# A change to a kernel

A Trainium2 kernel in raw Bass. Each change is traced through the code before it is run; then its result is given, and at the end why.

## The inputs

From the reference program:

~~~python
kernel_name = 'mk_xattn_seq_d2_seqx_r8_72f5ce'
~~~

The reference program's inputs, by name, type and shape:

~~~text
x: float32 [64, 128, 160]
ctx_768: float32 [64, 120, 96]
L0_xattn_n1_g: float32 [160]
L0_xattn_n1_b: float32 [160]
L0_xattn_q1: float32 [160, 160]
L0_xattn_k1: float32 [160, 160]
L0_xattn_v1: float32 [160, 160]
L0_xattn_o1_w: float32 [160, 160]
L0_xattn_o1_b: float32 [160]
L0_xattn_n2_g: float32 [160]
L0_xattn_n2_b: float32 [160]
L0_xattn_q2: float32 [160, 160]
L0_xattn_k2: float32 [96, 160]
L0_xattn_v2: float32 [96, 160]
L0_xattn_o2_w: float32 [160, 160]
L0_xattn_o2_b: float32 [160]
L0_xattn_n3_g: float32 [160]
L0_xattn_n3_b: float32 [160]
L0_xattn_ff_w1: float32 [160, 1280]
L0_xattn_ff_b1: float32 [1280]
L0_xattn_ff_w2: float32 [640, 160]
L0_xattn_ff_b2: float32 [160]
L1_xattn_Wq: float32 [160, 160]
L1_xattn_Wk: float32 [96, 160]
L1_xattn_Wv: float32 [96, 160]
L1_xattn_Wq_ca: float32 [4, 160]
L1_xattn_Wk_ca: float32 [96, 160]
L1_xattn_Wv_ca: float32 [96, 160]
L1_xattn_Wout: float32 [160, 160]
L1_xattn_b_out: float32 [160]
~~~

## The kernel

This version passes the check below. Parts that the changes do not touch are left out, as marked.

~~~python
import concourse.bass as bass
from concourse import mybir
from contextlib import ExitStack
F32 = mybir.dt.float32
F32R = mybir.dt.float32r
BF16 = mybir.dt.bfloat16
ALU = mybir.AluOpType
ACT = mybir.ActivationFunctionType
AX = mybir.AxisListType
B, N, D = 64, 128, 160
NC_, C = 120, 96
H, DH = 20, 8
D0, D1 = 128, 32
GROUPS = H // 4
# ... lines 15 to 17 left out
HL, DL = 8, 20
CA = 4
NE = NC_ - CA
LA, LB = 100, 60
LO = 32
# ... lines 23 to 27 left out
class Memory:
    def __init__(self, nc, ctx):
        def sb(name, shape, dt=F32):
            return ctx.enter_context(nc.sbuf_tensor(name, shape, dt))
        self.held = ctx.enter_context(nc.semaphore("held"))
        self.X = sb("X", [N, B, D])
# ... lines 34 to 39 left out
        self.ident = sb("ident", [128, 128])
        self.identb = sb("identb", [128, 128], BF16)
        self.sel = sb("sel", [128, H, 128], BF16)
        self.quad = sb("quad", [128, 4])
        self.ones = sb("ones", [128, 4, 32])
        self.one32 = sb("one32", [128, 32])
        self.NM = sb("NM", [128, 128], BF16)
        self.NMT = sb("NMT", [128, 128], BF16)
        self.negmax = sb("negmax", [128, H])
# ... lines 49 to 56 left out
        self.rec = sb("rec", [128, 2, 256])
        self.aT = sb("aT", [128, 256])
        self.ctxT = sb("ctxT", [C, 2, NC_])
        self.ps = [ctx.enter_context(nc.psum_tensor(f"bank{i}", [128, 512], F32)) for i in range(8)]
def setup(nc, ctx, M, d):
    sem = lambda n: ctx.enter_context(nc.semaphore(n))
    x_loaded = [sem(f"x_loaded{k}") for k in range(8)]
    vectors_loaded, zeroed, placed, stats_done, means_done = (
        sem(n) for n in ("vectors_loaded", "zeroed", "placed", "stats_done0", "means_done0"))
    block = ctx.enter_context(nc.Block())
    @block.sync
    def _(sp):
        for k in range(8):
            sp.dma_start(M.X[:, 8 * k:8 * k + 8, :], d["x"][8 * k:8 * k + 8].rearrange("b n d -> n b d"))\
              .then_inc(x_loaded[k], 16)
    @block.scalar
    def _(act):
        names = ["n1_g", "n1_b", "n2_g", "n2_b", "n3_g", "n3_b"]
        for k, n in enumerate(names):
            act.dma_start(M.LN[:, k, :], d["L0_xattn_" + n].partition_broadcast(N)).then_inc(vectors_loaded, 16)
        names = ["L0_xattn_o1_b", "L0_xattn_o2_b", "L0_xattn_ff_b2", "L1_xattn_b_out"]
        for k, n in enumerate(names):
            act.dma_start(M.BIAS[:, k, :], d[n].partition_broadcast(N)).then_inc(vectors_loaded, 16)
        act.wait_ge(vectors_loaded, 160)
    @block.gpsimd
    def _(pool):
        pool.memset(M.ident[:, :], 0.0).then_inc(zeroed, 1)
        pool.memset(M.sel[:, :, :], 0.0).then_inc(zeroed, 1)
        pool.memset(M.ones[:, :, :], 0.0).then_inc(zeroed, 1)
        pool.memset(M.one32[:, :], 1.0).then_inc(zeroed, 1)
        pool.memset(M.quad[:, :], 1.0).then_inc(zeroed, 1)
        pool.memset(M.NM[:, :], 0.0).then_inc(zeroed, 1)
# ... lines 89 to 92 left out
        pool.affine_select(out=M.sel[:, :, :], in_=M.sel[:, :, :], compare_op=ALU.not_equal, fill=1.0, base=0,
                           pattern=[[-1, H], [0, 128]], channel_multiplier=1).then_inc(placed, 1)
        pool.wait_ge(placed, 2)
        pool.affine_select(out=M.sel[:, :, :], in_=M.sel[:, :, :], compare_op=ALU.not_equal, fill=1.0, base=-LO,
                           pattern=[[-1, H], [0, 128]], channel_multiplier=1).then_inc(placed, 1)
# ... lines 98 to 102 left out
        for i in range(4):
            pool.memset(M.ones[:, i, DH * i:DH * i + DH], 1.0).then_inc(placed, 1)
        pool.tensor_copy(M.identb[:, :], M.ident[:, :]).then_inc(placed, 1)
        pool.wait_ge(placed, 10)
    @block.vector
    def _(dve):
        for k in range(8):
            dve.wait_ge(x_loaded[k], 16)
            with dve.Fori(8 * k, 8 * k + 8) as b:
                row_statistics(dve, M, b, b, stats_done, means_done)
def row_statistics(dve, M, b, done, stats_done, means_done):
    hold(dve, M)
    dve.bn_stats(M.stats[:, :], M.X[:, b, :]).then_inc(stats_done, 1)
# ... lines 116 to 129 left out
def normalise(pool, M, j, u, ln, step, h_free):
    base = NORM_STEPS * j + 3
    h, hs, X = M.h[:, u, :], M.hs[:, u], M.X[:, j, :]
    h_free(pool, j)
    hold(pool, M)
    pool.tensor_tensor(M.xc[:, :], X, M.MV[:, j, 0:1].broadcast_to([N, D]), ALU.subtract).then_inc(step, 1)
    pool.wait_ge(step, base + 1)
    hold(pool, M)
    pool.tensor_tensor(h, M.xc[:, :], M.RSTD[:, bass.ds(j, 1)].broadcast_to([N, D]), ALU.mult).then_inc(step, 1)
    pool.wait_ge(step, base + 2)
    pool.tensor_tensor(M.xc[:, :], h, M.LN[:, ln, :], ALU.mult).then_inc(step, 1)
# ... lines 141 to 147 left out
    high = hs[:, 0:1, :].bitcast(F32).broadcast_to([N, 2, D1])
    pool.tensor_tensor(hs[:, 1::2, :], tail, high, ALU.subtract).then_inc(step, 1)
def stack_weight(dve, raw, out, n, done, base):
    dve.tensor_copy(out[:, :], raw[:, :]).then_inc(done, 1)
    dve.wait_ge(done, base + 1)
    dve.tensor_tensor(out[64:128, :], raw[64:128, :], out[64:128, :].bitcast(F32), ALU.subtract).then_inc(done, 1)
    dve.wait_ge(done, base + 2)
def attention(nc, ctx, M, d, cross):
    tag = "c" if cross else "s"
    nk = NC_ if cross else N
    wname = "2" if cross else "1"
    ctx = ctx.enter_context(ExitStack())
    def sb(name, shape, dt=F32):
        return ctx.enter_context(nc.sbuf_tensor(f"{name}_{tag}", shape, dt))
    def sem(name):
        return ctx.enter_context(nc.semaphore(f"{name}_{tag}"))
    nq = D if cross else 3 * D
    wq0, wq_raw, wqs = sb("wq0", [D0, nq]), sb("wq_raw", [128, nq]), sb("wqs", [128, nq], F32R)
    wkv = sb("wkv", [C, 2 * D])
# ... lines 167 to 173 stand in the diff
    blocks_ready = sem("blocks_ready")
    ctx_loaded = [sem("ctx_loaded0"), sem("ctx_loaded1")]
    norm_step, h_used = sem("norm_step"), sem("h_used")
# ... lines 177 to 192 stand in the diff
        with eng.Fori(1, (B - 2) // 2) as half:
            for u in range(2):
                stage(2 * half + u, u, True, True)
        stage(B - 2, 0, False, True)
        stage(B - 1, 1, False, False)
    block = ctx.enter_context(nc.Block())
    @block.sync
    def _(sp):
        q, o = d[f"L0_xattn_q{wname}"], d[f"L0_xattn_o{wname}_w"]
        k, vv = d[f"L0_xattn_k{wname}"], d[f"L0_xattn_v{wname}"]
        loads = [(wo0[:, :], o[0:D0]), (wo1[:, :], o[D0:D])]
        for n, w in enumerate([q] if cross else [q, k, vv]):
            loads.append((wq0[:, n * D:n * D + D], w[0:D0]))
            loads += [(wq_raw[32 * r:32 * r + 32, n * D:n * D + D], w[D0:D]) for r in range(4)]
        if cross:
            loads += [(wkv[:, 0:D], k), (wkv[:, D:2 * D], vv)]
        for to, src in loads:
            sp.dma_start(to, src).then_inc(w_loaded, 16)
        if cross:
            for u in range(2):
                sp.dma_start(M.ctxT[:, u, :], d["ctxT"][u]).then_inc(ctx_loaded[u], 16)
            with sp.Fori(0, (B - 2) // 2) as half:
                for u in range(2):
                    sp.wait_ge(qkv_done, 2 * half + u + 1)
                    sp.dma_start(M.ctxT[:, u, :], d["ctxT"][2 * half + u + 2]).then_inc(ctx_loaded[u], 16)
    n_loads = 2 + 5 * (1 if cross else 3) + (2 if cross else 0)
# ... lines 219 to 225 stand in the diff
            if isinstance(j, int) and j < 2:
                return
            pool.wait_ge(h_used, j - 1)
# ... lines 229 to 240 stand in the diff
                pool.wait_ge(pv_done, 5 * (j - 1))
            hold(pool, M)
            to = bass.AP(vpad, u * H * 32, [[2 * H * 32, nk], [128, GROUPS], [32 + DH, 4], [1, DH]])
            pool.tensor_copy(to, v[0:nk, :].rearrange("p (g i e) -> p g i e", g=GROUPS, e=DH)).then_inc(v_ready, 1)
        def add_bias(j):
            pool.wait_ge(norm_step, NORM_STEPS * (j + 1) + 3)
            hold(pool, M)
            pool.tensor_tensor(M.X[:, j, :], M.X[:, j, :], M.BIAS[:, int(cross), :], ALU.add)\
                .then_inc(bias_added, 1)
# ... lines 250 to 256 stand in the diff
        place_blocks(0, 0)
        ahead(2, 0)
        place_v(1, 1)
        place_blocks(1, 1)
        ahead(3, 1)
        with pool.Fori(1, (B - 2) // 2) as half:
            for u in range(2):
                place_v(2 * half + u, u)
                place_blocks(2 * half + u, u)
                ahead(2 * half + u + 2, u)
        place_v(B - 2, 0)
        place_blocks(B - 2, 0)
        place_v(B - 1, 1)
        place_blocks(B - 1, 1)
    @block.scalar
    def _(act):
        def copy_hT(j):
            act.wait_ge(h_used, j + 1)
            if not (isinstance(j, int) and j < 1):
                act.wait_ge(qkv_done, j)
            act.activation(M.hT[:, :], TR[:, 0:128], ACT.Copy).then_inc(hT_ready, 1)
            act.activation(M.hsT[:, :], TR[:, 128:256], ACT.Copy).then_inc(hT_ready, 1)
        def high_halves(j):
            act.wait_ge(qkv_done, j + 1)
            if not (isinstance(j, int) and j < 1):
                act.wait_ge(turned, 3 * j)
                act.wait_ge(v_ready, j)
            q4 = QKV[:, 0:D].rearrange("p (n d) -> p n d", d=DH).unsqueeze(2).broadcast_to([N, H, 2, DH])
            k4 = QKV[0:nk, D:2 * D].rearrange("p (n d) -> p n d", d=DH).unsqueeze(2).broadcast_to([nk, H, 2, DH])
# ... lines 286 to 323 stand in the diff
            q4 = QKV[:, 0:D].rearrange("p (n d) -> p n d", d=DH).unsqueeze(2).broadcast_to([N, H, 2, DH])
            k4 = QKV[0:nk, D:2 * D].rearrange("p (n d) -> p n d", d=DH).unsqueeze(2).broadcast_to([nk, H, 2, DH])
            qh = split_stack(qs[:, :], slice(0, 1)).bitcast(F32).broadcast_to([N, H, 2, DH])
            kh = split_stack(ks[0:nk, :], slice(0, 1)).bitcast(F32).broadcast_to([nk, H, 2, DH])
            dve.tensor_tensor(split_stack(qs[:, :], slice(1, None, 2)), q4, qh, ALU.subtract).then_inc(low_ready, 1)
            dve.tensor_tensor(split_stack(ks[0:nk, :], slice(2, 4)), k4, kh, ALU.subtract).then_inc(low_ready, 1)
# ... lines 330 to 336 stand in the diff
            elif part == 1:
                src = TURN[:, :].rearrange("p (g n) -> p g n", g=4)[:, :, 0:nk]
                dve.tensor_copy(kT[:, u, 0:4, 0:nk], src).then_inc(turned_copied, 1)
            else:
                dve.tensor_copy(qT[:, u, 4, :], TURN[:, 0:128])
# ... lines 342 to 368 stand in the diff
            dve.tensor_tensor(M.X[:, i, :], QKV[:, 0:D], M.X[:, i, :], ALU.add).then_inc(x_ready, 1)
            dve.wait_ge(x_ready, i + 1)
            row_statistics(dve, M, i, i, stats_done, means_done)
        low_halves(0)
        for part in range(3):
            copy_turned(0, 0, part)
        low_halves(1)
        for part in range(3):
# ... lines 377 to 393 stand in the diff
            divide(i)
        pipeline(dve, stage)
        residual(B - 1)
    @block.tensor
    def _(pe):
        def turn_h(j, u):
# ... lines 400 to 405 stand in the diff
        def project(j, u):
            pe.wait_ge(hT_ready, 2 * (j + 1))
            if cross:
                pe.wait_ge(ctx_loaded[u], 16 * ((j - u) // 2 + 1) if isinstance(j, int) else ctx_count(j, u))
            if not (isinstance(j, int) and j < 1):
                pe.wait_ge(low_ready, 2 * j)
            if not (isinstance(j, int) and j < 3):
                pe.wait_ge(x_ready, j - 2)
            pe.matmul(QKV[:, 0:nq], M.hT[:, :], wq0[:, :], start=True, stop=False)
            last = pe.matmul(QKV[:, 0:nq], M.hsT[:, :], wqs[:, :], start=False, stop=True)
            if cross:
                last = pe.matmul(QKV[0:NC_, D:3 * D], M.ctxT[:, u, :], wkv[:, :], start=True, stop=True)
            last.then_inc(qkv_done, 1)
        def ctx_count(j, u):
            return 8 * j + (16 - 8 * u)
        def turn_stack(j, part):
            pe.wait_ge(low_ready, 2 * (j + 1))
            if part > 0 or not (isinstance(j, int) and j < 1):
                pe.wait_ge(turned_copied, 3 * j + part)
            blocks = [[(qs, g, g) for g in range(4)], [(ks, g, g) for g in range(4)], [(qs, 4, 0), (ks, 4, 1)]][part]
            for src, g, at in blocks:
                rows = N if src is qs else nk
                last = pe.transpose(TURN[:, 128 * at:128 * at + rows], src[0:rows, 128 * g:128 * g + 128].bitcast(F32),
                                    M.ident[0:rows, 0:rows])
# ... lines 430 to 439 stand in the diff
                for g in range(4):
                    r = 32 * c
# ... lines 442 to 493 stand in the diff
            project(j, j)
            for part in range(3):
                turn_stack(j, part)
# ... lines 497 to 508 stand in the diff
                    turn_h(i + 2, u)
                if c:
                    weighted(i, u, c - 1)
                if c == 1 and not (isinstance(i, int) and i < 1):
# ... lines 513 to 523 stand in the diff
        pipeline(pe, stage)
        project_out(B - 1, B)
    ctx.close()
def feed_forward(nc, ctx, M, d):
    ctx = ctx.enter_context(ExitStack())
    G, Q = B // 4, 4
    def sb(name, shape, dt=F32):
        return ctx.enter_context(nc.sbuf_tensor(f"{name}_f", shape, dt))
    def sem(name):
        return ctx.enter_context(nc.semaphore(f"{name}_f"))
    w1, w1_raw, w1s = sb("w1", [D0, 2 * FF]), sb("w1_raw", [128, 2 * FF]), sb("w1s", [128, 2 * FF], F32R)
# ... lines 535 to 537 left out
    w_loaded, w_split, norm_step, h_used, hT_ready, bias_added = (
        sem(n) for n in ("w_loaded", "w_split", "norm_step", "h_used", "hT_ready", "bias_added"))
    up_done, gate_ready, f_ready, down_done, x_ready = (
        sem(n) for n in ("up_done", "gate_ready", "f_ready", "down_done", "x_ready"))
    A, GP, DOWN = M.ps[0:2], M.ps[2:4], M.ps[4:6]
    TR = M.ps[6]
    block = ctx.enter_context(nc.Block())
# ... lines 545 to 555 left out
    def _(sp):
        sp.dma_start(w1[:, :], d["L0_xattn_ff_w1"][0:D0]).then_inc(w_loaded, 16)
        for r in range(4):
            sp.dma_start(w1_raw[32 * r:32 * r + 32, :], d["L0_xattn_ff_w1"][D0:D]).then_inc(w_loaded, 16)
        sp.dma_start(w2[:, :, :], d["L0_xattn_ff_w2"].rearrange("(t p) n -> p t n", p=128)).then_inc(w_loaded, 16)
        sp.dma_start(b1[:, :], d["ff_b1T"]).then_inc(w_loaded, 16)
    @block.gpsimd
    def _(pool):
        reciprocal_deviation(pool, M, norm_step)
        def h_free(pool, j):
            if isinstance(j, int) and j < 2:
                return
            pool.wait_ge(h_used, j - 1)
        def ahead(j, u):
            normalise(pool, M, j, u, 4, norm_step, h_free)
            pool.wait_ge(norm_step, NORM_STEPS * (j + 1) + 3)
            hold(pool, M)
            pool.tensor_tensor(M.X[:, j, :], M.X[:, j, :], M.BIAS[:, 2, :], ALU.add).then_inc(bias_added, 1)
        ahead(0, 0)
        ahead(1, 1)
        with pool.Fori(1, B // 2) as half:
            for u in range(2):
                ahead(2 * half + u, u)
    @block.scalar
    def _(act):
        def copy_hT(k, u, q):
            act.wait_ge(h_used, Q * k + q + 1)
            if q == 0 and not (isinstance(k, int) and k < 2):
                act.wait_ge(up_done, FT * (k - 1))
            act.activation(hT[:, u, N * q:N * q + N], TR[:, 0:128], ACT.Copy).then_inc(hT_ready, 1)
            act.activation(hsT[:, u, N * q:N * q + N], TR[:, 128:256], ACT.Copy).then_inc(hT_ready, 1)
# ... lines 587 to 602 left out
    def _(dve):
        dve.wait_ge(w_loaded, 16 * 7)
        stack_weight(dve, w1_raw, w1s, 2 * FF, w_split, 0)
        def gated(k, u, t):
            dve.wait_ge(gate_ready, FT * k + t + 1)
            if t == 0 and not (isinstance(k, int) and k < 2):
                dve.wait_ge(down_done, Q * (k - 1))
            dve.scalar_tensor_tensor(f[:, u, t, :], A[(u + t) % 2][:, :], b1[:, t:t + 1], gate[:, (u + t) % 2, :],
                                     ALU.add, ALU.mult).then_inc(f_ready, 1)
        def residual(k, q):
            j = Q * k + q
            dve.wait_ge(down_done, j + 1)
            dve.wait_ge(bias_added, j + 1)
            dve.tensor_tensor(M.X[:, j, :], DOWN[q % 2][:, 0:D], M.X[:, j, :], ALU.add).then_inc(x_ready, 1)
        def stage(k, u, up, ahead, down):
            for t in range(FT):
                if up:
                    gated(k, u, t)
                if down and t < Q:
                    residual(k - 1, t)
        pipeline(dve, stage, True)
    @block.tensor
    def _(pe):
        def turn_h(k, q):
            j = Q * k + q
            pe.wait_ge(norm_step, NORM_STEPS * (j + 1) + 3)
            if not (isinstance(j, int) and j < 1):
                pe.wait_ge(hT_ready, 2 * j)
# ... lines 631 to 633 left out
        def up_tile(k, u, t):
            if t == 0:
                pe.wait_ge(hT_ready, 2 * Q * (k + 1))
            if not (isinstance(k, int) and FT * k + t < 2):
                pe.wait_ge(f_ready, FT * k + t - 1)
            for bank, at in ((GP, FF), (A, 0)):
                out, cols = bank[(u + t) % 2][:, :], slice(at + 128 * t, at + 128 * t + 128)
                pe.matmul(out, w1[:, cols], hT[:, u, :], start=True, stop=False)
                last = pe.matmul(out, w1s[:, cols], hsT[:, u, :], start=False, stop=True)
            last.then_inc(up_done, 1)
        def down(k, u, q):
            j = Q * k + q
            pe.wait_ge(f_ready, FT * (k + 1))
            if not (isinstance(j, int) and j < 2):
                pe.wait_ge(x_ready, j - 1)
            for t in range(FT):
                last = pe.matmul(DOWN[q % 2][:, 0:D], f[:, u, t, N * q:N * q + N], w2[:, t, :], start=(t == 0),
# ... lines 651 to 666 left out
def second_block(nc, ctx, M, d, out):
    ctx = ctx.enter_context(ExitStack())
    def sb(name, shape, dt=F32):
        return ctx.enter_context(nc.sbuf_tensor(f"{name}_l", shape, dt))
    def sem(name):
        return ctx.enter_context(nc.semaphore(f"{name}_l"))
# ... lines 673 to 694 left out
        sem(n) for n in ("x1_copied", "xpad_copied", "bias_added", "k2b_ready", "ca32_ready"))
    turned, xT_ready, qk_done, qk_ready, v_done, v_ready, v2_ready, wk2_done, wk2_ready = (
        sem(n) for n in ("turned", "xT_ready", "qk_done", "qk_ready", "v_done", "v_ready", "v2_ready", "wk2_done",
                         "wk2_ready"))
    s_done, s_reduced, nm_ready, nm_turned, nmT_ready = (
        sem(n) for n in ("s_done", "s_reduced", "nm_ready", "nm_turned", "nmT_ready"))
    st_done, p_ready, pv_done, rec_ready, hs1_ready, hs_ready = (
        sem(n) for n in ("st_done", "p_ready", "pv_done", "rec_ready", "hs1_ready", "hs_ready"))
    s2_done, max2_ready, e2_ready, sum2_ready, p2_ready, p2_turned, p2T_ready, ca2_done = (
        sem(n) for n in ("s2_done", "max2_ready", "e2_ready", "sum2_ready", "p2_ready", "p2_turned", "p2T_ready",
                         "ca2_done"))
    aT_ready, out_done, y_ready = sem("aT_ready"), sem("out_done"), sem("y_ready")
    stored = [sem("stored0"), sem("stored1")]
    S, ST = M.ps[0:2], M.ps[2:4]
    PV, PV1, TR, PRJ = M.ps[4:8]
# ... lines 710 to 713 left out
    scale = DL ** -0.5
# ... lines 715 to 726 left out
    block = ctx.enter_context(nc.Block())
    @block.sync
    def _(sp):
# ... lines 730 to 732 left out
        for to, name, r0, r1 in loads:
# ... lines 734 to 760 left out
    def _(pool):
# ... lines 762 to 837 left out
        def copy_nmT(j):
            act.wait_ge(nm_turned, j + 1)
            if not first(j):
                act.wait_ge(st_done, NCH * j)
            act.activation(M.NMT[:, :], TR[:, 0:64].bitcast(BF16), ACT.Copy).then_inc(nmT_ready, 1)
        def exps(i, c):
            act.wait_ge(st_done, NCH * i + c + 1)
            if not first(i):
                act.wait_ge(pv_done, 4 * (i - 1) + c // 2 + 1)
            rows, cols = (N, C) if c < 4 else (NE, N)
            to = M.p[0:rows, c // 2, 256 * (c % 2):256 * (c % 2) + 256]
            act.activation(to.rearrange("p (k n) -> p k n", k=2)[:, :, 0:cols],
                           ST[c % 2][0:rows, 0:256].rearrange("p (k n) -> p k n", k=2)[:, :, 0:cols], ACT.Exp,
                           scale=scale).then_inc(p_ready, 1)
# ... lines 852 to 899 left out
        def split_max(j):
            dve.wait_ge(s_reduced, NCH * (j + 1))
            if not first(j):
                dve.wait_ge(nm_turned, j)
            parts = ((C, 0, 8), (N, 8, 16))
            for rows, a, b in parts:
                dve.tensor_copy(M.NM[0:rows, a:b], M.negmax[0:rows, a:b]).then_inc(nm_ready, 1)
            dve.wait_ge(nm_ready, 4 * j + 2)
            for rows, a, b in parts:
                dve.tensor_tensor(M.NM[0:rows, LO + a:LO + b], M.negmax[0:rows, a:b], M.NM[0:rows, a:b],
                                  ALU.subtract).then_inc(nm_ready, 1)
# ... lines 911 to 985 left out
    def _(pe):
# ... lines 987 to 1000 left out
        def project_qk(j, u):
# ... lines 1002 to 1010 left out
            for s in range(S2):
                last = pe.matmul(PRJ[:, S2 * T2 + NE * s:S2 * T2 + NE * s + NE], wk[:, T2 * s:T2 * s + T2],
# ... lines 1013 to 1019 left out
        def fold_keys(j, u):
            pe.wait_ge(k2b_ready, 2 * (j + 1))
            for s in range(S2):
                out = wk2_ps[:, 32 * s:32 * s + 32]
                pe.matmul(out, wqT_a[:, T2 * s:T2 * s + T2], k2b[:, 0, :], start=True, stop=False)
                last = pe.matmul(out, wqT_b[:, T2 * s:T2 * s + T2], k2b[0:LB, 1, :], start=False, stop=True)
            last.then_inc(wk2_done, 1)
        def scores(j, u, c):
            if not (isinstance(j, int) and NCH * j + c < 2):
                pe.wait_ge(s_reduced, NCH * j + c - 1)
            bank, r = S[c % 2], c % 4
            if c < 4:
                last = pe.matmul(bank[0:C, 0:256], caq[32 * r:32 * r + 32, u, :], qk[32 * r:32 * r + 32, u, 0:256],
                                 start=True, stop=True, tile_position=(32 * r, 0))
            else:
                for s in range(S2):
                    last = pe.matmul(bank[:, 128 * s:128 * s + NE], q_of(u, s, r), k_of(u, s, r),
                                     start=True, stop=True, tile_position=(32 * r, 0))
            last.then_inc(s_done, 1)
        def turn_max(j):
            pe.wait_ge(nm_ready, 4 * (j + 1))
            pe.wait_ge(wk2_ready, min(j + 2, B) if isinstance(j, int) else j + 2)
            pe.transpose(TR[:, 0:64].bitcast(BF16), M.NM[:, :], M.identb[:, :]).then_inc(nm_turned, 1)
        def scores_T(i, u, c):
            if c == 0:
                pe.wait_ge(nmT_ready, i + 1)
            if not (isinstance(i, int) and NCH * i + c < 2):
                pe.wait_ge(p_ready, NCH * i + c - 1)
            bank, r = ST[c % 2], c % 4
            rows, cols = (N, C) if c < 4 else (NE, N)
            for s in range(S2):
                at = bank[0:rows, 128 * s:128 * s + cols]
                if c < 4:
                    pe.matmul(at, q_of(u, s, r), caq[32 * r:32 * r + 32, u, :], start=True, stop=False,
                              tile_position=(32 * r, 0))
                else:
                    pe.matmul(at, k_of(u, s, r), q_of(u, s, r), start=True, stop=False, tile_position=(32 * r, 0))
                last = pe.matmul(at, M.sel[:, 2 * c + s, 0:rows], M.NMT[:, 0:cols], start=False, stop=True)
            last.then_inc(st_done, 1)
        def weighted(i, u, pair):
            pe.wait_ge(p_ready, NCH * i + 2 * pair + 2)
# ... lines 1061 to 1066 left out
            sums = (num1, den1) if branch else (num, den)
# ... lines 1068 to 1071 left out
            for k in range(4):
                last = pe.matmul(sums[1][32 * k:32 * k + 32, cols * t:cols * t + cols], M.one32[0:rows, :],
                                 M.p[0:rows, pair, 128 * k:128 * k + cols], start=True, stop=True)
            last.then_inc(pv_done, 1)
        def scores2(i, u):
            pe.wait_ge(hs1_ready, i + 1)
            for t in range(S2):
                last = pe.matmul(s2_ps, hs1[:, C * t:C * t + C], wk2[:, u, 32 * t:32 * t + 32], start=(t == 0),
                                 stop=(t == 1))
            last.then_inc(s2_done, 1)
# ... lines 1082 to 1084 left out
        def weighted2(i, u):
            pe.wait_ge(p2T_ready, i + 1)
            for t in range(S2):
                last = pe.matmul(ca2_ps[:, T2 * t:T2 * t + T2], v2[:, u, T2 * t:T2 * t + T2], p2T[:, :], start=True,
                                 stop=True)
            last.then_inc(ca2_done, 1)
        def project_out(i, j):
            pe.wait_ge(hs_ready, 2 * (i + 1))
            pe.wait_ge(v2_ready, j)
            for t in range(S2):
                last = pe.matmul(PRJ[:, 0:D], res[:, T2 * t:T2 * t + T2], wout[:, t, :], start=(t == 0), stop=(t == 1))
            last.then_inc(out_done, 1)
# ... lines 1097 to 1145 left out
def layouts(given):
# ... lines 1147 to 1151 left out
    def padded(w, place):
        to = np.zeros((w.shape[0], 256), w.dtype)
        for n in range(HL):
            to[:, place(n):place(n) + DL] = w[:, DL * n:DL * n + DL]
        return to
    wqa = padded(given["L1_xattn_Wq"], pairs)
    spread = np.zeros((C, N), np.float32)
    kmask = np.zeros((D, HL * CA), np.float32)
    vmask = np.zeros((HL * CA, 256), np.float32)
    for n in range(HL):
        mine = slice(DL * n, DL * n + DL)
        wqa[mine, pairs(n) + DL:pairs(n) + DL + CA] = given["L1_xattn_Wq_ca"][:, mine].T
        kmask[mine, CA * n:CA * n + CA] = 1
        vmask[CA * n:CA * n + CA, fours(n):fours(n) + DL] = 1
    spread[np.linspace(0, C - 1, N).astype(np.int64), np.arange(N)] = 1
    return {
        "ctxT": given["ctx_768"].transpose(0, 2, 1),
        "ff_b1T": given["L0_xattn_ff_b1"].reshape(2 * FT, 128).T,
        "wqa": wqa,
        "l_wk": padded(given["L1_xattn_Wk"], pairs),
        "l_wv": padded(given["L1_xattn_Wv"], fours),
        "l_wvca": padded(given["L1_xattn_Wv_ca"], fours),
        "l_wqT": padded(given["L1_xattn_Wq"].T, fours),
        "l_wout": padded(given["L1_xattn_Wout"].T, fours).T.reshape(2, 128, D).transpose(1, 0, 2),
        "spread": spread, "kmask": kmask, "vmask": vmask,
    }
def build(nc, d, out):
    ctx = ExitStack()
    with ctx:
        M = Memory(nc, ctx)
        with ExitStack() as scope:
            setup(nc, scope, M, d)
        attention(nc, ctx, M, d, False)
        attention(nc, ctx, M, d, True)
        feed_forward(nc, ctx, M, d)
        second_block(nc, ctx, M, d, out)
def kernel(**inputs):
    import numpy as np
    import concourse.bacc as bacc
    from concourse.bass_utils import run_bass_kernel_spmd
    nc = bacc.Bacc("TRN2", target_bir_lowering=False, num_devices=1)
    given = {name: np.ascontiguousarray(a) for name, a in inputs.items()}
    laid = layouts(given)
    arrays = {"in_" + name: np.ascontiguousarray(a) for name, a in {**given, **laid}.items()}
    d = {name[3:]: nc.dram_tensor(name, a.shape, mybir.dt.from_np(a.dtype), kind="ExternalInput").ap()
         for name, a in arrays.items()}
    out = nc.dram_tensor("out_0", (B, N, D), F32, kind="ExternalOutput").ap()
    build(nc, d, out)
    return run_bass_kernel_spmd(nc, [arrays], core_ids=[0]).results[0]["out_0"]
~~~

## The check

Each version is built for the chip and then run in the instruction-level simulator with its race detector on. The run must end, and the outputs must be finite and agree with the reference within bounds. A version can fail by a data race, a semaphore race, a deadlock, NaN or inf, wrong values, a read of memory that it has not written, or a refusal by the build. The simulator fills memory that was never written with NaN and refuses most reads of bytes that still belong to an earlier tile.

## Change 1, to the kernel above

~~~diff
--- before.py
+++ after.py
@@ -167,7 +167,11 @@
     wo0, wo1 = sb("wo0", [D0, D]), sb("wo1", [D1, D])
     qs, ks = sb("qs", [N, H * 32], F32R), sb("ks", [N, H * 32], F32R)
     qT, kT = sb("qT", [128, 2, GROUPS, N], F32R), sb("kT", [128, 2, GROUPS, N], F32R)
-    qB, kB = sb("qB", [128, 2, 4, N], F32R), sb("kB", [128, 2, 4, N], F32R)
+    kB = sb("kB", [128, 2, 4, N], F32R)
+    p, pT = sb("p", [N, 2, 5, 512]), sb("pT", [128, 5, 512])
+    sums = sb("sums", [N, 2, H])
+    rec, rec8 = sb("rec", [N, H]), sb("rec8", [N, D])
+    recT = sb("recT", [128, 256])
     v = sb("v", [128, D])
     vpad = sb("vpad", [128, 2, H, 32])
     w_loaded, w_split, vpad_zero = sem("w_loaded"), sem("w_split"), sem("vpad_zero")
@@ -177,16 +181,22 @@
     hT_ready, qkv_done, high_ready, v_copied, low_ready, v_ready = (
         sem(n) for n in ("hT_ready", "qkv_done", "high_ready", "v_copied", "low_ready", "v_ready"))
     turned, turned_copied, s_done, s_reduced = (sem(n) for n in ("turned", "turned_copied", "s_done", "s_reduced"))
-    nm_ready, nm_turned, nmT_ready = (sem(n) for n in ("nm_ready", "nm_turned", "nmT_ready"))
-    st_done, p_ready, pv_done = (sem(n) for n in ("st_done", "p_ready", "pv_done"))
-    rec_ready, aT_ready, o_done, x_ready = (sem(n) for n in ("rec_ready", "aT_ready", "o_done", "x_ready"))
+    p_ready, p_turned, pT_even, pT_odd, pv_done = (
+        sem(n) for n in ("p_ready", "p_turned", "pT_even", "pT_odd", "pv_done"))
+    rec_ready, rec_turned, recT_ready = (sem(n) for n in ("rec_ready", "rec_turned", "recT_ready"))
+    aT_ready, o_done, x_ready = (sem(n) for n in ("aT_ready", "o_done", "x_ready"))
     bias_added, stats_done, means_done = (sem(n) for n in ("bias_added", "stats_done", "means_done"))
-    S, ST = M.ps[0:2], M.ps[2:4]
+    S, PT = M.ps[0:2], M.ps[2:4]
     PV, TR, QKV, TURN = M.ps[4:8]
-    numA, denA, numB, denB = PV[:, 0:128], PV[:, 128:256], PV[0:32, 256:384], PV[32:64, 384:512]
+    numA, numB = PV[:, 0:128], PV[0:32, 256:384]
     scale = DH ** -0.5
     def heads(c):
         return [4 * g + c for g in range(4)] if c < 4 else [16 + j for j in range(4)]
+    def wait_pT(eng, i, c):
+        if c % 2:
+            eng.wait_ge(pT_odd, 2 * i + c // 2 + 1)
+        else:
+            eng.wait_ge(pT_even, 3 * i + c // 2 + 1)
     def pipeline(eng, stage):
         stage(0, 0, True, True)
         stage(1, 1, True, True)
@@ -219,7 +229,6 @@
     @block.gpsimd
     def _(pool):
         pool.memset(vpad[:, :, :, :], 0.0).then_inc(vpad_zero, 1)
-        pool.memset(qB[:, :, :, :].bitcast(F32), 0.0).then_inc(vpad_zero, 1)
         pool.memset(kB[:, :, :, :].bitcast(F32), 0.0).then_inc(vpad_zero, 1)
         reciprocal_deviation(pool, M, norm_step)
         def h_free(pool, j):
@@ -229,12 +238,10 @@
         def place_blocks(j, u):
             pool.wait_ge(turned_copied, 3 * (j + 1))
             if not (isinstance(j, int) and j < 2):
-                pool.wait_ge(st_done, 5 * (j - 1))
+                pool.wait_ge(s_done, 5 * (j - 1))
             hold(pool, M)
-            for to, src, n in ((kB, kT, nk), (qB, qT, N)):
-                pool.tensor_tensor(to[:, u, :, 0:n], src[:, u, 4:5, 0:n].bitcast(F32).broadcast_to([128, 4, n]),
-                                   M.quad[:, :].unsqueeze(2).broadcast_to([128, 4, n]), ALU.mult)\
-                    .then_inc(blocks_ready, 1)
+            pool.tensor_tensor(kB[:, u, :, 0:nk], kT[:, u, 4:5, 0:nk].bitcast(F32).broadcast_to([128, 4, nk]),
+                               M.quad[:, :].unsqueeze(2).broadcast_to([128, 4, nk]), ALU.mult).then_inc(blocks_ready, 1)
         def place_v(j, u):
             pool.wait_ge(v_copied, j + 1)
             if not (isinstance(j, int) and j < 2):
@@ -250,7 +257,7 @@
         def ahead(j, u):
             normalise(pool, M, j, u, 2 * int(cross), norm_step, h_free)
             add_bias(j)
-        pool.wait_ge(vpad_zero, 3)
+        pool.wait_ge(vpad_zero, 2)
         ahead(0, 0)
         ahead(1, 1)
         place_v(0, 0)
@@ -286,38 +293,53 @@
             act.activation(split_stack(qs[:, :], slice(0, None, 2)), q4, ACT.Copy).then_inc(high_ready, 1)
             act.activation(split_stack(ks[0:nk, :], slice(0, 2)), k4, ACT.Copy).then_inc(high_ready, 1)
             act.activation(v[0:nk, :], QKV[0:nk, 2 * D:3 * D], ACT.Copy).then_inc(v_copied, 1)
-        def copy_nmT(j):
-            act.wait_ge(nm_turned, j + 1)
-            if not (isinstance(j, int) and j < 1):
-                act.wait_ge(st_done, 5 * j)
-            act.activation(M.NMT[:, :], TR[:, 0:64].bitcast(BF16), ACT.Copy).then_inc(nmT_ready, 1)
-        def exps(i, u, c):
-            act.wait_ge(st_done, 5 * i + c + 1)
+        def exps(j, u, c):
+            act.wait_ge(s_reduced, 5 * j + c + 1)
+            if not (isinstance(j, int) and j < 2):
+                act.wait_ge(p_turned, 5 * (j - 2) + c + 1)
+            if c == 0 and not (isinstance(j, int) and j < 2):
+                act.wait_ge(rec_ready, 2 * (j - 1))
+            for k, n in enumerate(heads(c)):
+                last = act.activation(p[:, u, c, 128 * k:128 * k + nk], S[(u + c) % 2][:, 128 * k:128 * k + nk], ACT.Exp,
+                                      bias=M.negmax[:, 4 * c + k:4 * c + k + 1], accum_out=sums[:, u, n:n + 1])
+            last.then_inc(p_ready, 1)
+        def copy_even(i, u, c):
+            act.wait_ge(p_turned, 5 * i + c + 1)
             if not (isinstance(i, int) and i < 1):
                 act.wait_ge(pv_done, 5 * (i - 1) + c + 1)
-            act.activation(M.p[0:nk, c, :], ST[(u + c) % 2][0:nk, :], ACT.Exp, scale=scale).then_inc(p_ready, 1)
+            act.activation(pT[0:nk, c, :], PT[(u + c) % 2][0:nk, :], ACT.Copy).then_inc(pT_even, 1)
+        def copy_recT(i):
+            act.wait_ge(rec_turned, i + 1)
+            if not (isinstance(i, int) and i < 1):
+                act.wait_ge(aT_ready, 2 * i)
+            act.activation(recT[:, 0:128], TR[:, 256:384], ACT.Copy).then_inc(recT_ready, 1)
+            act.activation(recT[0:32, 128:256], TR[0:32, 384:512], ACT.Copy).then_inc(recT_ready, 1)
         copy_hT(0)
         high_halves(0)
         copy_hT(1)
         high_halves(1)
-        copy_nmT(0)
+        for c in range(5):
+            exps(0, 0, c)
         def stage(i, u, a, b):
-            exps(i, u, 0)
-            if a:
-                copy_hT(i + 2)
-            exps(i, u, 1)
-            exps(i, u, 2)
-            if a:
-                high_halves(i + 2)
-            exps(i, u, 3)
-            exps(i, u, 4)
-            if b:
-                copy_nmT(i + 1)
+            for c in range(5):
+                if c % 2 == 0:
+                    copy_even(i, u, c)
+                if a and c == 0:
+                    copy_hT(i + 2)
+                if b:
+                    exps(i + 1, 1 - u, c)
+                if a and c == 2:
+                    high_halves(i + 2)
+                if c == 2:
+                    copy_recT(i)
         pipeline(act, stage)
     @block.vector
     def _(dve):
         dve.wait_ge(w_loaded, 16 * n_loads)
-        stack_weight(dve, wq_raw, wqs, nq, w_split, 0)
+        for w in (wq0, wq_raw):
+            dve.tensor_scalar(w[:, 0:D], w[:, 0:D], scale, None, op0=ALU.mult).then_inc(w_split, 1)
+        dve.wait_ge(w_split, 2)
+        stack_weight(dve, wq_raw, wqs, nq, w_split, 2)
         def low_halves(j):
             dve.wait_ge(high_ready, 2 * (j + 1))
             dve.wait_ge(v_copied, j + 1)
@@ -330,7 +352,7 @@
         def copy_turned(j, u, part):
             dve.wait_ge(turned, 3 * j + part + 1)
             if part == 0 and not (isinstance(j, int) and j < 2):
-                dve.wait_ge(st_done, 5 * (j - 1))
+                dve.wait_ge(s_done, 5 * (j - 1))
             if part == 0:
                 out, src = qT[:, u, 0:4, :], TURN[:, :].rearrange("p (g n) -> p g n", g=4)
                 dve.tensor_copy(out, src).then_inc(turned_copied, 1)
@@ -342,27 +364,28 @@
                 dve.tensor_copy(kT[:, u, 4, 0:nk], TURN[:, 128:128 + nk]).then_inc(turned_copied, 1)
         def reduce_max(j, u, c):
             dve.wait_ge(s_done, 5 * j + c + 1)
-            if c == 0 and not (isinstance(j, int) and j < 1):
-                dve.wait_ge(nm_ready, 2 * j)
             src = S[(u + c) % 2][:, :].rearrange("p (g n) -> p g n", g=4)[:, :, 0:nk]
             dve.tensor_reduce(M.negmax[:, 4 * c:4 * c + 4], src, AX.X, ALU.max, negate=True).then_inc(s_reduced, 1)
-        def split_max(j):
-            dve.wait_ge(s_reduced, 5 * (j + 1))
-            if not (isinstance(j, int) and j < 1):
-                dve.wait_ge(nm_turned, j)
-            dve.tensor_copy(M.NM[:, 0:H], M.negmax[:, :]).then_inc(nm_ready, 1)
-            dve.wait_ge(nm_ready, 2 * j + 1)
-            dve.tensor_tensor(M.NM[:, LO:LO + H], M.negmax[:, :], M.NM[:, 0:H], ALU.subtract).then_inc(nm_ready, 1)
+        def copy_odd(i, u, c):
+            dve.wait_ge(p_turned, 5 * i + c + 1)
+            if not (isinstance(i, int) and i < 1):
+                dve.wait_ge(pv_done, 5 * (i - 1) + c + 1)
+            dve.tensor_copy(pT[0:nk, c, :], PT[(u + c) % 2][0:nk, :]).then_inc(pT_odd, 1)
+        def reciprocals(i, u):
+            dve.wait_ge(p_ready, 5 * (i + 1))
+            if not (isinstance(i, int) and i < 1):
+                dve.wait_ge(rec_turned, i)
+            dve.reciprocal(rec[:, :], sums[:, u, :]).then_inc(rec_ready, 1)
+            dve.wait_ge(rec_ready, 2 * i + 1)
+            dve.tensor_copy(rec8[:, :].rearrange("p (n d) -> p n d", d=DH),
+                            rec[:, :].unsqueeze(2).broadcast_to([N, H, DH])).then_inc(rec_ready, 1)
         def divide(i):
             dve.wait_ge(pv_done, 5 * (i + 1))
+            dve.wait_ge(recT_ready, 2 * (i + 1))
             if not (isinstance(i, int) and i < 1):
-                dve.wait_ge(aT_ready, 2 * i)
                 dve.wait_ge(o_done, i)
-            dve.reciprocal(M.rec[:, 0, 0:128], denA).then_inc(rec_ready, 1)
-            dve.reciprocal(M.rec[0:32, 0, 128:256], denB).then_inc(rec_ready, 1)
-            dve.wait_ge(rec_ready, 2 * i + 2)
-            dve.tensor_tensor(M.aT[:, 0:128], numA, M.rec[:, 0, 0:128], ALU.mult).then_inc(aT_ready, 1)
-            dve.tensor_tensor(M.aT[0:32, 128:256], numB, M.rec[0:32, 0, 128:256], ALU.mult).then_inc(aT_ready, 1)
+            dve.tensor_tensor(M.aT[:, 0:128], numA, recT[:, 0:128], ALU.mult).then_inc(aT_ready, 1)
+            dve.tensor_tensor(M.aT[0:32, 128:256], numB, recT[0:32, 128:256], ALU.mult).then_inc(aT_ready, 1)
         def residual(i):
             dve.wait_ge(o_done, i + 1)
             dve.wait_ge(bias_added, i + 1)
@@ -377,17 +400,18 @@
             copy_turned(1, 1, part)
         for c in range(5):
             reduce_max(0, 0, c)
-        split_max(0)
         def stage(i, u, a, b):
             for c in range(5):
+                if c % 2:
+                    copy_odd(i, u, c)
                 if b:
                     reduce_max(i + 1, 1 - u, c)
+                if c == 0:
+                    reciprocals(i, u)
                 if c == 1 and not (isinstance(i, int) and i < 1):
                     residual(i - 1)
                 if a and c == 3:
                     low_halves(i + 2)
-            if b:
-                split_max(i + 1)
             if a:
                 for part in range(3):
                     copy_turned(i + 2, u, part)
@@ -400,6 +424,8 @@
             pe.wait_ge(norm_step, NORM_STEPS * (j + 1) + 3)
             if not (isinstance(j, int) and j < 1):
                 pe.wait_ge(hT_ready, 2 * j)
+            if not (isinstance(j, int) and j < 3):
+                pe.wait_ge(recT_ready, 2 * (j - 2))
             pe.transpose(TR[:, 0:128], M.h[:, u, 0:D0], M.ident[:, :])
             pe.transpose(TR[:, 128:256], M.hs[:, u].rearrange("p k d -> p (k d)").bitcast(F32), M.ident[:, :])\
               .then_inc(h_used, 1)
@@ -430,10 +456,10 @@
             last.then_inc(turned, 1)
         def scores(j, u, c):
             if not (isinstance(j, int) and 5 * j + c < 2):
-                pe.wait_ge(s_reduced, 5 * j + c - 1)
+                pe.wait_ge(p_ready, 5 * j + c - 1)
             bank = S[(u + c) % 2]
             if c == 4:
-                pe.wait_ge(blocks_ready, 2 * (j + 1))
+                pe.wait_ge(blocks_ready, j + 1)
                 last = pe.matmul(bank[:, :], qT[:, u, 4, :], kB[:, u].rearrange("p k n -> p (k n)"),
                                  start=True, stop=True)
             else:
@@ -442,52 +468,38 @@
                     last = pe.matmul(bank[:, 128 * g:128 * g + nk], qT[r:r + 32, u, g, :], kT[r:r + 32, u, g, 0:nk],
                                      start=True, stop=True, tile_position=(r, 0))
             last.then_inc(s_done, 1)
-        def turn_max(j):
-            pe.wait_ge(nm_ready, 2 * (j + 1))
-            pe.wait_ge(hT_ready, 2 * min(j + 2, B) if isinstance(j, int) else 2 * (j + 2))
-            pe.transpose(TR[:, 0:64].bitcast(BF16), M.NM[:, :], M.identb[:, :]).then_inc(nm_turned, 1)
-        def scores_T(i, u, c):
-            if c == 0:
-                pe.wait_ge(nmT_ready, i + 1)
-            if not (isinstance(i, int) and 5 * i + c < 2):
-                pe.wait_ge(p_ready, 5 * i + c - 1)
-            bank = ST[(u + c) % 2]
-            if c == 4:
-                pe.matmul(bank[0:nk, :], kT[:, u, 4, 0:nk], qB[:, u].rearrange("p k n -> p (k n)"),
-                          start=True, stop=False, skip_group_check=True)
+        def turn_p(i, u, c):
+            pe.wait_ge(p_ready, 5 * i + c + 1)
+            if c >= 2:
+                wait_pT(pe, i, c - 2)
+            elif not (isinstance(i, int) and i < 1):
+                wait_pT(pe, i - 1, c + 3)
             for k in range(4):
-                out, r = bank[0:nk, 128 * k:128 * k + 128], 32 * c
-                if c < 4:
-                    pe.matmul(out, kT[r:r + 32, u, k, 0:nk], qT[r:r + 32, u, k, :], start=True, stop=False,
-                              tile_position=(r, 0))
-                last = pe.matmul(out, M.sel[:, 4 * c + k, 0:nk], M.NMT[:, :], start=False, stop=(c < 4 or k == 3),
-                                 skip_group_check=(c == 4))
-            last.then_inc(st_done, 1)
+                last = pe.transpose(PT[(u + c) % 2][0:nk, 128 * k:128 * k + N], p[:, u, c, 128 * k:128 * k + nk],
+                                    M.ident[:, :])
+            last.then_inc(p_turned, 1)
+        def turn_rec(i, j):
+            pe.wait_ge(rec_ready, 2 * (i + 1))
+            pe.wait_ge(hT_ready, 2 * j)
+            pe.transpose(TR[:, 256:384], rec8[:, 0:D0], M.ident[:, :])
+            pe.transpose(TR[0:32, 384:512], rec8[:, D0:D], M.ident[:, :]).then_inc(rec_turned, 1)
         def weighted(i, u, c):
-            pe.wait_ge(p_ready, 5 * i + c + 1)
+            wait_pT(pe, i, c)
             if c == 0:
                 pe.wait_ge(v_ready, i + 1)
                 if not (isinstance(i, int) and i < 1):
                     pe.wait_ge(aT_ready, 2 * i)
             for k, n in enumerate(heads(c)):
-                p = M.p[0:nk, c, 128 * k:128 * k + 128]
                 out = numA[32 * k:32 * k + 32, :] if c < 4 else numB
-                pe.matmul(out, vpad[0:nk, u, n, :], p, start=(c == 0), stop=(c == 3 or (c == 4 and k == 3)),
-                          skip_group_check=True)
-                if c == 4:
-                    last = pe.matmul(denB, M.ones[0:nk, k, :], p, start=False, stop=(k == 3), skip_group_check=True)
-            if c < 4:
-                for k in range(4):
-                    last = pe.matmul(denA[32 * k:32 * k + 32, :], M.ones[0:nk, c, :],
-                                     M.p[0:nk, c, 128 * k:128 * k + 128], start=False, stop=(c == 3),
-                                     skip_group_check=True)
+                last = pe.matmul(out, vpad[0:nk, u, n, :], pT[0:nk, c, 128 * k:128 * k + 128], start=(c == 0),
+                                 stop=(c == 3 or (c == 4 and k == 3)), skip_group_check=True)
             last.then_inc(pv_done, 1)
         def project_out(i, j):
             pe.wait_ge(aT_ready, 2 * (i + 1))
             pe.wait_ge(low_ready, 2 * j)
             pe.matmul(QKV[:, 0:D], M.aT[:, 0:128], wo0[:, :], start=True, stop=False)
             pe.matmul(QKV[:, 0:D], M.aT[0:32, 128:256], wo1[:, :], start=False, stop=True).then_inc(o_done, 1)
-        pe.wait_ge(w_split, 2)
+        pe.wait_ge(w_split, 4)
         pe.wait_ge(w_loaded, 16 * n_loads)
         for j in range(2):
             turn_h(j, j)
@@ -497,12 +509,11 @@
         pe.wait_ge(turned_copied, 3)
         for c in range(5):
             scores(0, 0, c)
-        turn_max(0)
         def stage(i, u, a, b):
-            if b:
-                pe.wait_ge(turned_copied, 3 * (i + 2))
             for c in range(5):
-                scores_T(i, u, c)
+                turn_p(i, u, c)
+                if b and c == 0:
+                    pe.wait_ge(turned_copied, 3 * (i + 2))
                 if b:
                     scores(i + 1, 1 - u, c)
                 if a and c == 0:
@@ -513,11 +524,11 @@
                     project_out(i - 1, min(i + 2, B) if isinstance(i, int) else i + 2)
                 if a and c == 2:
                     project(i + 2, u)
+                if c == 2:
+                    turn_rec(i, min(i + 3, B) if isinstance(i, int) else i + 3)
             if a:
                 turn_stack(i + 2, 0)
             weighted(i, u, 4)
-            if b:
-                turn_max(i + 1)
             if a:
                 turn_stack(i + 2, 1)
                 turn_stack(i + 2, 2)
~~~

### Trace

1. Hunks in order.
   - Buffers: `qB` goes. `p` [128,2,5,512], `pT` [128,5,512], `sums`, `rec`, `rec8` and `recT` arrive.
   - Semaphores: nm_*, nmT_* and `st_done` go. `p_turned`, `pT_even`, `pT_odd`, `rec_turned` and `recT_ready` arrive. Banks 2-3 become `PT`, and `wait_pT` is added.
   - Pool: the `qB` memset and placement go, so `vpad_zero` is 2 and `blocks_ready` is one per j. Its guard is `s_done`.
   - ACT: `exps` moves to stage i+1 and reads `S`. `copy_even` and `copy_recT` are new.
   - DVE: query weights are scaled, `copy_odd` and `reciprocals` are new, `split_max` goes, and `divide` uses `recT`.
   - PE: `turn_p` and `turn_rec` replace `scores_T` and `turn_max`. `turn_h` gains a `recT_ready` wait. `weighted` reads `pT`. `w_split` is 4.

2. Space. `p` is 20480 bytes, `pT` 10240 and the small ones 1904, less 4096 for `qB`: about 28 KiB net per partition. `X` is 40 KiB, the visible rest of Memory roughly 11 KiB and the attention tensors roughly 34 KiB. Against about 208 KiB usable there is wide room. The tags keep `rec_s` distinct from `rec`.

3. Weights. Two `tensor_scalar` increments give `w_split` 2. `stack_weight(..., 2)` waits 3, then 4, and PE waits 4. Both `wq0` and `wq_raw` columns 0:D are scaled after `w_loaded`, before the high/low split. Scores therefore carry the scale, and Exp needs none. Keys and values are untouched.

4. Does exps pair the right maximum and head? `reduce_max` puts block g of c in column 4c+g, and the bias is `4*c+k`. The sum goes to `n`, which is 4k+c or 16+k. `rec8` repeats n over 8 columns, so its transpose has row 8n+e. In `numA`, row 32g+8i+e is head 4g+i, which is 8(4g+i)+e. `numB` row 8j+e matches columns 128:160. Layouts agree.

5. S banks. With t=5j+c, the bank is t%2. `scores` waits `p_ready` t-1, so exps t-2 is complete, and that had waited for `s_reduced`. ACT reads bank t only after DVE's reduction of t, so the two readers never meet on one bank.
   Is the single `negmax` overwritten early? `reduce_max(j+1,c)` needs `s_done` 5(j+1)+c+1. That score waited `p_ready` 5j+c+4, past exps(j,c) at 5j+c+1. Closed.

6. PT banks. `turn_p` at t needs the copy of t-2. For c=0 it is `wait_pT(i-1,3)`: odd, 2(i-1)+2. For c=1 it is c=4: even, 3(i-1)+3. For c=2 it is even 3i+1, for c=3 odd 2i+1, for c=4 even 3i+2. The counts are three even and two odd copies per i, each semaphore with a single producer engine. At i=0, c<2 is skipped, where no copy exists. Rows are [0:nk], and the cross case (nk=120) transposes and copies only those.

7. `p` and `sums` reuse. exps(2,0,0) waits `p_turned` 1 and `rec_ready` 2, so turn_p(0,0) and both reciprocal operations of 0 are done. exps(j,c) waits 5(j-2)+c+1 for its own slice. `sums` is read by DVE only after `p_ready` 5(i+1). The increment sits on the fourth activation; the Trainium skill ("PSUM — Partial Sum Buffer") gives ScalarE a strict FIFO queue and says increments attached to an engine instruction fire at completion.

8. `pT`: both copies wait `pv_done` 5(i-1)+c+1, so weighted(i-1,c) has read the slice. `weighted` waits for the matching copy.

9. TR holds h in 0:256 and reciprocals in 256:512 of one bank. Can PE write while ACT reads? turn_rec(i) waits `hT_ready` 2(i+3), capped at 128. At i=0 that is 6: copy_hT(2), fed by turn_h(2) issued at c=0. For i=61 it is 128. For i=62 and 63 the minimum gives 128, already reached. Conversely turn_h(3) waits `recT_ready` 2, after copy_recT(0). turn_h(2) has no reciprocal before it. Closed both ways.

10. Reciprocal chain. `rec` to `rec8` has the `rec_ready` 2i+1 wait. The next i waits `rec_turned` i before overwriting `rec`, and the transposes waited `rec_ready` 2i, which covers the copy that read it. copy_recT waits `aT_ready` 2i before overwriting `recT`. `divide` waits `recT_ready` and `o_done` i. The latter implies PE saw `aT_ready` 2i, so the dropped wait is covered.

11. PV accumulation without denominators. At c=0 each k starts its own quadrant, and k=0 clears quadrant 0 of the bank. The skill's page on PSUM gives the clear as bank × quadrant. At c=4 the first `numB` matmul finds clear bits and overwrites; the next three add, with `vpad` zero outside each head's columns. The next start waits `aT_ready`.

12. qT, kT and kB. copy_turned(j,0) waits `s_done` 5(j-1), so scores(j-2) are complete. scores(j-2,4) waited `blocks_ready` j-1, so Pool's read of `kT[:,u,4:5]` is finished too. place_blocks(j) has the same guard for `kB`. The single increment matches `blocks_ready` j+1, and `vpad_zero` 2 matches the two remaining memsets.

13. Deadlock, prologue. PE turns both first batches, then scores(0,0,2) needs exps(0,0,0). ACT reaches it after high_halves(1), and DVE reaches reduce_max(0) after copy_turned(1). None needs scores(0).
   Middle stage i=10. PE: turn_p(10,0), scores(11,0) need exps(10,3), done; turn_h(12) needs `recT_ready` 20, from stage 9. ACT: copy_even(10,0), copy_hT(12), exps(11,0). DVE: reduce(11,0), reciprocals(10), copy_odd(10,1), reduce(11,1), residual(9).
   project_out(9) needs `low_ready` 24, from low_halves(11) in stage 9. project(12) needs `x_ready` 10, from residual(9). high_halves(12) follows project(12), and copy_recT(10) follows turn_rec(10), issued right after it. scores(11,3) needs exps(11,1) only; scores(11,4) needs exps(11,2), which ACT issues before high_halves. weighted(10,3) needs copy_odd(10,3), and weighted(10,4) needs copy_even(10,4), both independent of later PE work. divide(10) follows copy_turned(12), fed by turn_stack.
   Last: stage 63 has no new scores; turn_rec(63) needs `rec_ready` 128, and residual(62), the final project_out and residual(63) close it.

14. Later phases. `NM` is still fully zeroed at setup, so `turn_max` there transposes written bytes, with zeros where attention used to leave values. The second block's printed reads of `M.p` stay in rows and columns its own `exps` writes. Its use of `M.rec` is largely left out; nothing printed shows a dependence on attention having written it.

15. Operands. Transposes are fp32 to PSUM with the 128 by 128 `ident`, ACT and DVE copy PSUM to SBUF in fp32, the bias is a [128,1] SBUF operand, and Pool touches no PSUM.

16. Weighing. No fault was found. The riskiest new access is the shared TR bank between `turn_rec`, `turn_h` and ACT's copies, closed by `pe.wait_ge(hT_ready, 2 * j)` and `pe.wait_ge(recT_ready, 2 * (j - 2))`. The residual risk lies in the left-out lines of the second block. The forecast is a pass.

Verdict before the run: it passes the check (chance of passing: 88 in 100).

### Result

The version passed the check.

## Why change 1 passed

A near version deadlocked:

~~~text
DeadlockException: Deadlock detected!
simulate(): machine quiescent with 32 timeline(s) still parked — deadlock:
  core 0 I-1106: parked on SemWait { wait: SyncWait { sync_type: semaphore, id: 130, ant_name: Some("s_done_s"), wait_mode: sem_ge_imm, wait_value: Some(10), wait_reg: None }, receive_overhead_ns: 7 }
  core 0 I-1610: parked on SemWait { wait: SyncWait { sync_type: semaphore, id: 117, ant_name: Some("blocks_ready_s"), wait_mode: sem_ge_imm, wait_value: Some(4), wait_reg: None }, receive_overhead_ns: 29 }
[cut]
~~~

From that version to this one (the hunks that bear on the fault; one other is left out):

~~~diff
--- before.py
+++ after.py
@@ -460,5 +460,5 @@
             bank = S[(u + c) % 2]
             if c == 4:
-                pe.wait_ge(blocks_ready, 2 * (j + 1))
+                pe.wait_ge(blocks_ready, j + 1)
                 last = pe.matmul(bank[:, :], qT[:, u, 4, :], kB[:, u].rearrange("p k n -> p (k n)"),
                                  start=True, stop=True)
~~~

The place most likely to break was the count on `blocks_ready`. `place_blocks` used to loop over `kB` and `qB` and give two increments per j. It now issues one `tensor_tensor` for `kB` with a single `.then_inc(blocks_ready, 1)`. The line that keeps this right is `pe.wait_ge(blocks_ready, j + 1)` in `scores`.

The near version kept `2 * (j + 1)`. Its `scores(0, 0, 4)` wanted 2 and got it from `place_blocks(0, 0)` and `place_blocks(1, 1)`, whose `turned_copied` waits of 3 and 6 are met in the prologue. In stage 0, `scores(1, 1, 4)` wanted 4, which is the printed park on `blocks_ready_s`. A third increment needs `place_blocks(2, 0)`, which waits for `turned_copied` 9. That needs `turn_stack(2, ...)`, which PE issues only after this score. The count stays at 2. The park on `s_done_s` at 10 is, from the code, `reduce_max(1, 1, 4)`, waiting for 5 * 1 + 4 + 1.

The rule comes from the code: a wait's threshold must be reachable from increments that do not depend on this wait or on what its engine issues after it. The message confirms it. In the passing version `scores(1, 1, 4)` needs 2, already given.

The trace in hindsight. The forecast was right. Step 12 decided it: it matched one increment per j to `blocks_ready` j+1 and showed that `scores(j-2,4)` had waited for j-1, so the `kT` and `kB` reuse guards hold. Step 13 walked the ring that the near version breaks, though it did not name `blocks_ready` there. Step 14 rests partly on left-out lines of the second block, and step 2's total is partly an estimate. The pass settles both doubts for the simulator: the build found space, and the later phases met no unwritten memory. It settles nothing about the chip.

To carry over. When a change removes one of several increments that a producer gives per iteration, recompute every threshold on that semaphore. Test the second iteration too, since prologue increments can satisfy a stale threshold once, as they did here for j = 0.
